# A change to a kernel

A Trainium2 kernel in raw Bass. Each change is traced through the code before it is run; then its result is given, and at the end why.

## The inputs

From the reference program:

~~~python
kernel_name = 'mk_conv_attn_hybrid_d2_conv_nchw256_r4_55dfe7'
~~~

The reference program's inputs, by name, type and shape:

~~~text
x: float32 [32, 64, 56, 56]
L0_conv_weight: float32 [64, 64, 3, 3]
L1_attn_W_q: float32 [64, 32]
L1_attn_W_k: float32 [64, 32]
L1_attn_W_v: float32 [64, 32]
L1_attn_W_o: float32 [32, 64]
L1_attn_b_o: float32 [64]
L1_ffn_Wr: float32 [64, 8]
L1_ffn_br: float32 [8]
L1_ffn_W1: float32 [8, 64, 64]
L1_ffn_b1: float32 [8, 64]
L1_ffn_g1: float32 [8, 64]
L1_ffn_be1: float32 [8, 64]
L1_ffn_m1: float32 [8, 64]
L1_ffn_v1: float32 [8, 64]
L1_ffn_W2: float32 [8, 64, 64]
L1_ffn_b2: float32 [8, 64]
L1_ffn_g2: float32 [8, 64]
L1_ffn_be2: float32 [8, 64]
L1_ffn_m2: float32 [8, 64]
L1_ffn_v2: float32 [8, 64]
L1_ffn_Wo: float32 [8, 64, 64]
L1_ffn_bo: float32 [8, 64]
~~~

## The kernel

This version passes the check below. Parts that the changes do not touch are left out, as marked.

~~~python
import numpy as np
import concourse.bass as bass
from concourse import mybir
from contextlib import ExitStack
F32, F32R = mybir.dt.float32, mybir.dt.float32r
ALU, ACT, AX = mybir.AluOpType, mybir.ActivationFunctionType, mybir.AxisListType
P = 128
C = 64
HW = 56
PAIRS = HW // 2
HALF = PAIRS * HW
S = 2 * HALF
U = 32
HID, EXP = 64, 8
EP = EXP // 2
CH = 4
CW = HALF // CH
CP = PAIRS // CH
QC = 8
QW = HALF // QC
KB = -(-S // P)
SP = KB * P
MC = 7
MW = S // MC
KS = 3 * U
MR = 4
NMR = -(-KB // MR)
AHEAD = 5
PADW = HW + 2
RB = -(-HALF // P)
RW = RB * P
SCALE = 1.0 / float(np.sqrt(U))
N_M0 = 4 * CH + AHEAD * MR * MC + AHEAD
N_M = 4 * CH + KB * MC + NMR
STEPS = KB + 1
SLOT = QC * STEPS
DVE_LAG = 0.0
CONV_AT, NORMS_AT, STATS_AT = 3, 10, 85
def timeline(lag):
    order = []
    for c in range(QC):
        for k in range(0, KB, 2):
            order.append((c * STEPS + k, "attend", "score", (c, k)))
            if k + 1 < KB:
                order.append((c * STEPS + k + 1, "attend", "score", (c, k + 1)))
            order.append((c * STEPS + k + 3.1, "attend", "value", (c, k)))
        end, stage = ((c + 1) * STEPS, "attend") if c + 1 < QC else (0, "norms")
        order.append((end + 1.5, stage, "gather", (c,)))
        order.append((end + 4 + lag, stage, "project", (c,)))
        order += [(end + 5 + 1.4 * n + lag, stage, "divide", (c, n)) for n in range(4)]
    at = NORMS_AT
    for kind, q in (("mean", 0), ("mean", 1), ("var", 0), ("mean", 2), ("var", 1), ("mean", 3), ("var", 2), ("var", 3)):
        order.append((at + lag, "norms", kind, (q,)))
        if kind == "var":
            order.append((at + 5 + lag, "norms", "hi", (q,)))
        at += 2.5
    order += [(STATS_AT + 2.5 * m, "normalize", "stats", (m,)) for m in range(MC)]
    at = STATS_AT + 2.5 * MC
    order += [(at + 1, "normalize", "moments", ()), (at + 5 + lag, "normalize", "pair", ()), (at + 8 + lag, "normalize", "shift", ())]
    order += [(at + 12 + 4 * r + lag, "normalize", "pad", (r,)) for r in range(CH)]
    at = CONV_AT
    for kind, q in (("conv", 0), ("mean", 0), ("conv", 1), ("var", 0), ("mean", 1), ("conv", 2), ("var", 1), ("mean", 2),
                    ("conv", 3), ("var", 2), ("mean", 3), ("var", 3)):
        order.append((at + lag, "prepare", kind, (q,)))
        if kind == "var":
            order += [(at + 7 + 2 * n, "prepare", "proj", (q, n)) for n in range(4)]
        at += 3
    order += [(at + 5 + 3 * n + lag, "prepare", "values", (n,)) for n in range(2)]
    border = at + 12
    ahead = AHEAD * MR
    for b in range(KB):
        start, blocks, places, stage = (border, ahead, SLOT - 6 - border, "prepare") if b < ahead else (0.5, KB - ahead, border - 6, "attend")
        for m in range(MC):
            place = start + (b % ahead * MC + m) * places / (blocks * MC)
            order.append((place, stage, "max", (b, m)))
        if b % MR == MR - 1 or b == KB - 1:
            order.append((place + 1.3, stage, "blockmax", (b // MR,)))
            order.append((place + 2.6, stage, "negate", (b // MR,)))
            order.append((place + 4.2, stage, "row", (b // MR,)))
    return sorted(order, key=lambda entry: entry[0])
def rows_needed(c):
    return -(-(c + 1) * 2 * QW // (P * MR))
class Place:
    def __init__(self, slot, use, after):
        self.slot, self.use, self.after = slot, use, after
    def m(self, n):
        return n if self.slot is None else self.slot.count(N_M, N_M0 + n)
    def bank(self):
        return (self.use + (0 if self.slot is None else self.slot.c * N_M + N_M0)) % 2
class Image:
    def __init__(self, c, t=None):
        self.c, self.t, self.parity = c, t, c % 2
    def count(self, per, n):
        return self.c * per + n if self.t is None else self.t * (2 * per) + (self.c * per + n)
    def number(self):
        return self.c if self.t is None else self.t * 2 + self.c
def wait(engine, semaphore, value):
    if not isinstance(value, int) or value > 0:
        engine.wait_ge(semaphore, value)
def wait_apart(engine, semaphore, value, passed):
    wait(engine, semaphore, value)
    engine.sem_inc(passed, 1)
# ... lines 103 to 106 left out
        uses, after = {}, {}
        for _, stage, kind, args in order:
# ... lines 109 to 117 left out
        for _, stage, kind, args in order:
# ... lines 119 to 132 left out
def attention_phase(nc, images, x, conv_w, w_q, w_k, w_v, w_o, b_o, ident_in, block_in, pair_in, t2_dram, hi_dram, lo_dram, ident, feat):
# ... lines 134 to 136 left out
    with ctx:
        def sb(name, shape, dt=F32):
            return ctx.enter_context(nc.sbuf_tensor(name, shape, dt))
        def sem(name):
            return ctx.enter_context(nc.semaphore(name))
# ... lines 142 to 172 left out
        pb = [ctx.enter_context(nc.psum_tensor(f"bank{j}", [P, 512], F32)) for j in range(8)]
# ... lines 174 to 190 left out
        def proj_cols(tile, part, q, n):
            if n < 2:
                return tile[part, 0:S].rearrange("p (c a i) -> p c a i", a=2, i=QW)[:, q * CW // QW:(q + 1) * CW // QW, n, :]
            return tile[part, (n - 2) * HALF + q * CW:(n - 2) * HALF + (q + 1) * CW]
        def piece(tile, q):
            return tile[:, q * CW:(q + 1) * CW]
        with nc.Block() as block1:
            @block1.sync
            def _(sp):
                def load(dst, src):
                    sp.dma_start(dst, src).then_inc(loaded_w, 16)
                sp.dma_start(conv_raw[:], conv_w.rearrange("o i a b -> o i (a b)")).then_inc(conv_loaded, 16)
                load(ident[:], ident_in)
                load(block[:], block_in)
                load(pair[:], pair_in)
                for h in range(2):
                    rows = slice(h * C, (h + 1) * C)
                    for r in range(4):
                        load(wq_st[rows, r, :], w_q)
                        load(wk_st[rows, r, :], w_k)
                    load(wv_st[rows, :], w_v)
                    load(bo_col[rows, :], b_o.rearrange("(c a) -> c a", a=1))
                sp.wait_ge(fills_done, 1)
                load(wo_st[0:U, :], w_o)
                load(wo_st[C:C + U, :], w_o)
                def fetch(image):
                    n = image.number()
                    if image.c or image.t is not None:
                        sp.wait_ge(pad_hi, image.count(CH, 0))
                        sp.wait_ge(pad_lo, image.count(CH, 0))
                        sp.wait_ge(tres_ready, image.count(CH, 0))
                    src = x_flat[bass.ds(n, 1)].rearrange("i c n -> (i c) n")
                    for h in range(2):
                        sp.dma_start(xin[h * C:(h + 1) * C, :], src).then_inc(x_loaded, 16)
                    for h in range(2):
                        sp.dma_start(xpk[h * C:(h + 1) * C, :].rearrange("c (r w) -> c r w", w=HW),
                                     x_rows[bass.ds(n, 1), h].rearrange("i c r w -> (i c) r w")).then_inc(xpk_loaded, 16)
                def store(image):
                    n, par = image.number(), image.parity
                    def to(dram):
                        return dram[bass.ds(n, 1)].rearrange("i a c n -> (i a c) n")
                    sp.wait_ge(t2_ready, image.count(4 * QC, 4 * QC))
                    sp.dma_start(to(t2_dram), t2[:, par, :]).then_inc(t2_stored, 16)
                    sp.wait_ge(hi_ready, image.count(CH, CH))
                    sp.dma_start(to(hi_dram), hi[:].bitcast(F32)).then_inc(hi_stored, 16)
                    sp.wait_ge(lo_ready, image.count(CH, CH))
                    sp.dma_start(to(lo_dram), lo[:].bitcast(F32)).then_inc(lo_stored, 16)
                fetch(Image(0))
                fetch(Image(1))
                fetch(Image(2))
                store(Image(0))
                fetch(Image(3))
                store(Image(1))
                loops = (images - 4) // 2
                with sp.Fori(0, loops) as t:
                    for j in range(2):
                        fetch(Image(4 + j, t))
                        store(Image(2 + j, t))
                store(Image(images - 2))
                store(Image(images - 1))
                sp.wait_ge(t2_stored, 16 * images)
                sp.wait_ge(hi_stored, 16 * images)
                sp.wait_ge(lo_stored, 16 * images)
            @block1.gpsimd
            def _(gp):
                gp.memset(wo_st[:], 0.0).then_inc(fills_done, 1)
                gp.memset(den_st[:], 0.0)
                gp.memset(pad[:].bitcast(F32), 0.0)
                gp.memset(conv_st[:].bitcast(F32), 0.0)
                gp.memset(eps5[:], 1e-5)
                gp.memset(neg_max[:].bitcast(F32), 0.0)
                gp.memset(feat[:], 0.0)
                gp.memset(probs[:], 0.0)
                for j in range(2):
                    gp.memset(qs[j][:].bitcast(F32), 0.0)
                    gp.memset(ks[j][:].bitcast(F32), 0.0)
                    gp.memset(vs[j][:, :, 0:U], 0.0)
                    gp.memset(vs[j][:, :, U + 1:C], 0.0)
                    last = gp.memset(vs[j][:, :, U:U + 1], 1.0)
                last.then_inc(fills_done, 1)
                gp.wait_ge(fills_done, 3)
                def step(stage, kind, im, place, *a):
                    if kind == "pad":
                        r, = a
                        rows = slice(r * HW // CH, (r + 1) * HW // CH)
                        cols = slice(r * S // CH, (r + 1) * S // CH)
                        wait_apart(gp, pad_hi, im.count(CH, r + 1), pool_passed)
                        gp.tensor_scalar(xin[:, cols], xin[:, cols], gs[:, 0:1], gb[:, 0:1], ALU.mult, ALU.add).then_inc(pool_chain, 1)
                        gp.wait_ge(pool_chain, im.count(CH, 1 + r))
                        inner = pad[C:P, 1 + rows.start:1 + rows.stop, 1:1 + HW]
                        gp.tensor_tensor(inner, xin[C:P, cols].rearrange("c (h w) -> c h w", w=HW), inner.bitcast(F32), ALU.subtract).then_inc(pad_lo, 1)
                        gp.wait_ge(pad_lo, im.count(CH, r + 1))
                    elif (stage, kind) == ("prepare", "var"):
                        q, = a
                        gp.wait_ge(rstd_ready, im.count(CH, q + 1))
                        gp.tensor_tensor(piece(xn, q), piece(xn, q), rstd[:, q % 2, :], ALU.mult).then_inc(xn_ready, 1)
                        gp.wait_ge(xn_ready, im.count(CH, q + 1))
                        gp.tensor_tensor(piece(base[:, im.parity, :], q), piece(tres, q), piece(xn, q), ALU.add).then_inc(base_ready, 1)
                    elif (stage, kind) == ("norms", "var"):
                        q, = a
                        gp.wait_ge(rstd2_ready, im.count(CH, q + 1))
                        gp.tensor_tensor(piece(xn2, q), piece(xn2, q), rstd2[:, q % 2, :], ALU.mult).then_inc(xn2_ready, 1)
                        gp.wait_ge(xn2_ready, im.count(CH, q + 1))
                        gp.tensor_tensor(piece(feat, q), piece(feat, q), piece(xn2, q), ALU.add).then_inc(feat_ready, 1)
                        gp.wait_ge(hi_ready, im.count(CH, q + 1))
                        if q == 0:
                            wait(gp, lo_stored, im.count(16, 0))
                        gp.tensor_tensor(piece(lo, q), piece(xn2, q), piece(hi, q).bitcast(F32), ALU.subtract).then_inc(lo_ready, 1)
                walk(gp, images, 2.2, step)
            @block1.vector
            def _(dve):
# ... lines 302 to 310 left out
                by_tap = conv_raw[:].rearrange("o i t -> o t i")
                v.tensor_scalar(conv_neg[:], conv_raw[:], 0.0, None, ALU.is_lt).then_inc(dve_chain, 1)
                v.tensor_scalar(conv_raw[:], conv_raw[:], 0.0, None, ALU.is_gt).then_inc(dve_chain, 1)
                dve.wait_ge(dve_chain, 2)
                for h in range(2):
# ... lines 316 to 324 left out
                def step(stage, kind, im, place, *a):
                    par = im.parity
                    if kind == "max":
                        b, m = a
                        dve.wait_ge(m_done, place.m(place.use + 1))
                        v.tensor_reduce(part_max[:, b, m:m + 1], m_bank[place.bank()][:, 0:MW], AX.X, ALU.max).then_inc(m_used, 1)
                    elif kind == "blockmax":
                        r, = a
                        blocks = slice(r * MR, min((r + 1) * MR, KB))
                        dve.wait_ge(m_used, place.m(place.after))
                        v.tensor_reduce(block_max[:, blocks], part_max[:, blocks, :], AX.X, ALU.max).then_inc(negmax_ready, 1)
                    elif kind == "negate":
                        r, = a
                        blocks = slice(r * MR, min((r + 1) * MR, KB))
                        dve.wait_ge(negmax_ready, im.count(2 * NMR, 2 * r + 1))
                        v.tensor_scalar(neg_max[:, KS + blocks.start:KS + blocks.stop], block_max[:, blocks], -1.0, None, ALU.mult).then_inc(negmax_ready, 1)
                    elif kind == "row":
                        r, = a
# ... lines 343 to 345 left out
                    elif stage == "normalize":
# ... lines 347 to 351 left out
                        elif kind == "moments":
# ... lines 353 to 355 left out
                            v.tensor_copy(mv2[:, 0:1], mv[:, 0:1])
                            v.scalar_tensor_tensor(mv2[:, 1:2], mv[:, 0:1], mv[:, 0:1], mv[:, 1:2], ALU.mult, ALU.add).then_inc(moments_ready, 1)
                        elif kind == "pair":
                            dve.wait_ge(pair_done, im.count(1, 1))
# ... lines 360 to 364 left out
                        elif kind == "shift":
                            dve.wait_ge(gs_ready, im.count(1, 1))
                            v.tensor_scalar(gsq[:, 1:2], gm[:, 0:1], -1.0, None, ALU.mult).then_inc(dve_chain, 1)
                            dve.wait_ge(dve_chain, im.count(MC + 4, 2 + MC + 4))
                            v.tensor_tensor(gb[:, 0:1], gsq[:, 1:2], gs[:, 0:1], ALU.mult).then_inc(gb_ready, 1)
                    elif stage == "prepare":
                        if kind == "conv":
# ... lines 372 to 374 left out
                            dve.wait_ge(conv_done, im.count(CH, q + 1))
                            v.tensor_tensor(piece(tres, q), x0[:, 0:CW], piece(xpk, q), ALU.add).then_inc(tres_ready, 1)
                        elif kind == "mean":
                            q, = a
                            dve.wait_ge(mean_done, im.count(CH, q + 1))
                            v.tensor_tensor(piece(xn, q), piece(tres, q), x0[:, 0:CW], ALU.subtract).then_inc(cent_ready, 1)
                        elif kind == "proj":
# ... lines 382 to 387 left out
                            dve.wait_ge(part_hi, im.count(4 * CH, 4 * q + n + 1))
                            v.tensor_tensor(dst, src, dst.bitcast(F32), ALU.subtract).then_inc(m_used, 1)
                    elif kind == "project":
                        c, = a
# ... lines 392 to 394 left out
                    elif kind == "divide":
                        c, n = a
                        cols = slice(c * QW, (c + 1) * QW)
                        if n < 2:
                            half = slice(n * QW // 2, (n + 1) * QW // 2)
                            v.reciprocal(rden[:, half], x1[:, QW + half.start:QW + half.stop]).then_inc(t2_ready, 1)
                            return
                        dve.wait_ge(t2_ready, im.count(4 * QC, 4 * c + n))
                        if n == 2:
                            v.tensor_tensor(onorm[:], x1[:, 0:QW], rden[:], ALU.mult).then_inc(t2_ready, 1)
                        else:
                            v.scalar_tensor_tensor(t2[:, par, cols], onorm[:], bo_col[:, 0:1], base[:, par, cols], ALU.add, ALU.add).then_inc(t2_ready, 1)
                    elif stage == "norms" and kind == "mean":
                        q, = a
# ... lines 409 to 487 left out
            def _(pe):
# ... lines 489 to 491 left out
                for tap in range(9):
                    if tap >= 2:
                        pe.wait_ge(weights_ready, tap - 1)
                    mm(m_bank[tap % 2][:, 0:C], conv_sign[:, tap, :, :].rearrange("o h i -> o (h i)"), ident[0:C, 0:C], start=True, stop=True).then_inc(conv_turned, 1)
                pe.wait_ge(weights_ready, 9)
                pe.wait_ge(setup, 1)
                def step(stage, kind, im, place, *a):
                    par = im.parity
                    if kind == "max":
# ... lines 501 to 503 left out
                        wait(pe, m_used, place.m(place.use - 1))
                        mm(m_bank[place.bank()][:, 0:MW], qs[par][0:KS, b * P:(b + 1) * P], ks[par][0:KS, m * MW:(m + 1) * MW], start=True, stop=True).then_inc(m_done, 1)
                    elif kind == "row":
                        r, = a
# ... lines 508 to 512 left out
                    elif kind == "score":
# ... lines 514 to 518 left out
                        mm(s_bank[(c * KB + k) % 3][:, 0:2 * QW], ks[par][0:KS + 1, k * P:(k + 1) * P], qs[par][0:KS + 1, c * 2 * QW:(c + 1) * 2 * QW],
                           start=True, stop=True).then_inc(s_done, 1)
                    elif kind == "value":
                        c, k = a
# ... lines 523 to 544 left out
                    elif stage == "norms" and kind != "divide":
                        q, = a
                        if kind == "mean":
# ... lines 548 to 551 left out
                            else:
                                pe.wait_ge(rln2_ready, im.count(CH, q - 1))
                            mm(x1[:, 0:CW], block[:], piece(t2[:, par, :], q), start=True, stop=True).then_inc(mean2_done, 1)
                        elif kind == "var":
                            if q < 3:
# ... lines 557 to 559 left out
                            pe.wait_ge(sq2_ready, im.count(CH, q + 1))
                            mm(x1[:, 0:CW], block[:], sq2[:, q % 2, :], start=True, stop=True).then_inc(var2_done, 1)
                    elif kind == "pair":
                        pe.wait_ge(moments_ready, im.count(1, 1))
                        wait(pe, v_ready, im.count(2, 0))
                        mm(x0[:, 0:2], pair[:], mv2[:], start=True, stop=True).then_inc(pair_done, 1)
                    elif kind == "conv":
                        q, = a
# ... lines 568 to 578 left out
                    elif kind == "mean":
                        q, = a
                        pe.wait_ge(tres_ready, im.count(CH, q + 1))
                        if q:
                            pe.wait_ge(rln_ready, im.count(CH, q))
                        mm(x0[:, 0:CW], block[:], piece(tres, q), start=True, stop=True).then_inc(mean_done, 1)
                    elif kind == "var":
                        q, = a
# ... lines 587 to 590 left out
                        pe.wait_ge(sq_ready, im.count(CH, q + 1))
                        mm(x0[:, 0:CW], block[:], sq[:, q % 2, :], start=True, stop=True).then_inc(var_done, 1)
                    elif kind == "proj":
                        q, n = a
# ... lines 595 to 598 left out
                        rows = slice(h * C, (h + 1) * C)
                        mm(m_bank[place.bank()][:, 0:CW], weights[rows].rearrange("p r u -> p (r u)"), xn[rows, q * CW:(q + 1) * CW], start=True, stop=True).then_inc(m_done, 1)
                    elif kind == "values":
                        n, = a
# ... lines 603 to 618 left out
def rows_of(w):
    return w.rearrange("(e a) h k -> a h e k", a=2)
def expert_phase(nc, images, w_r, b_r, w1, b1, g1, be1, m1, v1, w2, b2, g2, be2, m2, v2, w3, b3, select_in,
                 t2_dram, hi_dram, lo_dram, out, ident, feat):
    out_rows = out.rearrange("i c (r a) w -> i a c r w", a=2)
    groups = images // 4
    ctx = ExitStack()
    with ctx:
        def sb(name, shape, dt=F32):
            return ctx.enter_context(nc.sbuf_tensor(name, shape, dt))
        def sem(name):
            return ctx.enter_context(nc.semaphore(name))
# ... lines 631 to 633 left out
        w1h, w1l = sb("w1h", [P, EXP * HID], F32R), sb("w1l", [P, EXP * HID], F32R)
        w2f = sb("w2f", [P, EP, P])
        w3f = sb("w3f", [P, EP, C])
        g2row, v2row, r2row, s2row = (sb(n, [P, EXP * HID]) for n in ("g2row", "v2row", "r2row", "s2row"))
        cols = {n: sb("col_" + n, [P, EP]) for n in ("b1", "g1", "be1", "m1", "v1", "b2", "g2", "be2", "m2", "v2")}
        tmp = {n: sb("tmp_" + n, [P, EP]) for n in ("l1", "r1", "s1", "d1", "p1", "c1", "l2", "r2", "s2", "d2", "p2", "c2", "n2")}
# ... lines 640 to 642 left out
        NB = 2 * RB
        logits, shifted, powers, gates = (sb(n, [P, NB, EXP]) for n in ("logits", "shifted", "powers", "gates"))
        top, total, inverse = sb("top", [P, NB]), sb("total", [P, NB]), sb("inverse", [P, NB])
        gates_t = sb("gates_t", [EXP, 2 * RW])
        gate_w = sb("gate_w", [P, EP, CW])
        bias_w = sb("bias_w", [P, CW])
        xs = sb("xs", [P, 4, CW], F32R)
        res = sb("res", [P, 2, CW])
        h1, h2 = sb("h1", [P, 2, 2, CW]), sb("h2", [P, 2, 2, CW])
        fin = sb("fin", [P, 2, CW])
        pb = [ctx.enter_context(nc.psum_tensor(f"ebank{j}", [P, 2, 512], F32)) for j in range(4)]
        bank1, bank2, bank3, bank4 = pb
        loaded, filled, cols_ready, row_ready, chain, w_ready = (sem(n) for n in ("loaded2", "filled2", "cols_ready", "rows_ready2", "chain2", "w_ready2"))
        c2_ready, b3_done, logits_done, shift_ready, powers_ready, gates_ready, turned, turn_saved = (
            sem(n) for n in ("c2_ready", "b3_done", "logits_done", "shift_ready", "powers_ready", "gates_ready", "turned", "turn_saved"))
        half_done = sem("half_done")
        gate_done, gate_saved, gate_passed = sem("gate_done"), sem("gate_saved"), sem("gate_passed")
        xs_loaded, res_loaded, res_ready = sem("xs_loaded"), sem("res_loaded"), sem("res_ready")
        a_done, a_half, h1_ready, b_done, h2_ready, c_done, fin_ready, stored = (
            sem(n) for n in ("a_done", "a_half", "h1_ready", "b_done", "h2_ready", "c_done", "fin_ready", "out_stored"))
        TURN_BANKS = -(-NB // 4)
        with nc.Block() as block2:
            @block2.sync
            def _(sp):
                def load(dst, src):
                    sp.dma_start(dst, src).then_inc(loaded, 16)
                load(select[:], select_in)
                for h in range(2):
                    load(w1f[h * C:(h + 1) * C, :].rearrange("d (e h) -> d e h", h=HID), w1.rearrange("e d h -> d e h"))
                    load(wr_sb[h * C:(h + 1) * C, :], w_r)
                    load(w3f[h * C:(h + 1) * C, :, :], rows_of(w3)[h])
                    for name, src in (("b1", b1), ("g1", g1), ("be1", be1), ("m1", m1), ("v1", v1), ("b2", b2), ("g2", g2), ("be2", be2), ("m2", m2), ("v2", v2)):
                        sp.dma_start(cols[name][h * C:(h + 1) * C, :], src.rearrange("(e a) h -> a h e", a=2)[h], allow_slow_non_contiguous=True).then_inc(loaded, 16)
                load(b3f[:], b3)
                load(br_row[:], b_r.partition_broadcast(P))
                load(g2row[:], g2.rearrange("e k -> (e k)").partition_broadcast(P))
                load(v2row[:], v2.rearrange("e k -> (e k)").partition_broadcast(P))
                sp.wait_ge(filled, 1)
                for h in range(2):
                    load(w2f[h * C:(h + 1) * C, :, h * HID:(h + 1) * HID], rows_of(w2)[h])
            LOADS = 16 * (1 + 2 * 13 + 4 + 2)
            @block2.gpsimd
            def _(gp):
                gp.memset(w2f[:], 0.0).then_inc(filled, 1)
                gp.memset(c2_st[:], 0.0)
                gp.memset(eps3[:], 1e-3).then_inc(filled, 1)
            @block2.scalar
            def _(act):
                s = nc.scalar
                act.preload_act_table_set("natural_log_exp_and_others")
                act.wait_ge(loaded, LOADS)
                act.wait_ge(filled, 2)
                s.activation(tmp["l1"][:], cols["v1"][:], ACT.Ln, bias=eps3[:])
                s.activation(tmp["l2"][:], cols["v2"][:], ACT.Ln, bias=eps3[:])
                s.activation(r2row[:], v2row[:], ACT.Ln, bias=eps3[:]).then_inc(row_ready, 1)
                act.wait_ge(row_ready, 1)
                s.activation(tmp["r1"][:], tmp["l1"][:], ACT.Exp, scale=-0.5)
                s.activation(tmp["r2"][:], tmp["l2"][:], ACT.Exp, scale=-0.5)
                s.activation(s2row[:], r2row[:], ACT.Exp, scale=-0.5).then_inc(row_ready, 1)
                act.wait_ge(shift_ready, 1)
                s.activation(powers[:], shifted[:], ACT.Exp).then_inc(powers_ready, 1)
            @block2.vector
            def _(dve):
                v = nc.vector
                links = [0]
                def link(ins):
                    links[0] += 1
                    ins.then_inc(chain, 1)
                    dve.wait_ge(chain, links[0])
                dve.wait_ge(loaded, LOADS)
                dve.wait_ge(filled, 2)
                link(v.tensor_copy(w1h[:], w1f[:]))
                v.tensor_tensor(w1l[:], w1f[:], w1h[:].bitcast(F32), ALU.subtract)
                dve.wait_ge(row_ready, 2)
                for n in "12":
                    v.tensor_tensor(tmp["s" + n][:], cols["g" + n][:], tmp["r" + n][:], ALU.mult)
                    link(v.tensor_tensor(tmp["d" + n][:], cols["b" + n][:], cols["m" + n][:], ALU.subtract))
                    link(v.tensor_tensor(tmp["p" + n][:], tmp["d" + n][:], tmp["s" + n][:], ALU.mult))
                    link(v.tensor_tensor(tmp["c" + n][:], tmp["p" + n][:], cols["be" + n][:], ALU.add))
                v.tensor_scalar(tmp["n2"][:], tmp["c2"][:], -1.0, None, ALU.mult)
                link(v.tensor_tensor(s2row[:], s2row[:], g2row[:], ALU.mult))
                v.tensor_tensor(w2f[:], w2f[:], s2row[:].rearrange("p (e m) -> p e m", e=EP), ALU.mult)
                for e in range(EXP):
                    rows = slice((e % 2) * HID, (e % 2 + 1) * HID)
                    last = v.tensor_copy(c2_st[rows, e // 2, e:e + 1], tmp["c2"][rows, e // 2:e // 2 + 1])
                last.then_inc(c2_ready, 1)
                dve.wait_ge(b3_done, 1)
                v.tensor_tensor(b3w[:, 0, :], bank4[0:EXP, 0, 0:C], b3f[:], ALU.add)
                v.tensor_tensor(b3w[:, 1, :], bank4[0:EXP, 0, 0:C], b3f[:], ALU.add)
                dve.wait_ge(logits_done, 1)
                link(v.scalar_tensor_tensor(logits[:], bank4[:, 1, 0:NB * EXP].rearrange("p (b e) -> p b e", e=EXP), 1.0 / images,
                                            br_row[:].rearrange("p (b e) -> p b e", b=1).broadcast_to([P, NB, EXP]), ALU.mult, ALU.add))
                link(v.tensor_reduce(top[:], logits[:], AX.X, ALU.max))
                v.tensor_tensor(shifted[:], logits[:], top[:].rearrange("p (b e) -> p b e", e=1).broadcast_to([P, NB, EXP]), ALU.subtract).then_inc(shift_ready, 1)
                dve.wait_ge(powers_ready, 1)
                link(v.tensor_reduce(total[:], powers[:], AX.X, ALU.add))
                link(v.reciprocal(inverse[:], total[:]))
                v.tensor_tensor(gates[:], powers[:], inverse[:].rearrange("p (b e) -> p b e", e=1).broadcast_to([P, NB, EXP]), ALU.mult).then_inc(gates_ready, 1)
                for n in range(TURN_BANKS):
                    b1_, b0_ = min(4 * n + 4, NB), 4 * n
                    dve.wait_ge(turned, n + 1)
                    v.tensor_copy(gates_t[:, b0_ * P:b1_ * P], bank3[0:EXP, n % 2, 0:(b1_ - b0_) * P]).then_inc(turn_saved, 1)
            @block2.tensor
            def _(pe):
                mm = nc.tensor.matmul
                pe.wait_ge(c2_ready, 1)
                for e in range(EP):
                    last = mm(bank4[0:EXP, 0, 0:C], c2_st[:, e, :], w3f[:, e, :], start=e == 0, stop=e == EP - 1)
                last.then_inc(b3_done, 1)
                for b in range(NB):
                    if b == RB:
                        last.then_inc(half_done, 1)
                        pe.wait_ge(half_done, 1)
                    rows = slice(b // RB * C, (b // RB + 1) * C)
                    at = b % RB * P
                    last = mm(bank4[:, 1, b * EXP:(b + 1) * EXP], feat[rows, at:at + P], wr_sb[rows, :], start=True, stop=True)
                last.then_inc(logits_done, 1)
                pe.wait_ge(gates_ready, 1)
                for n in range(TURN_BANKS):
                    if n >= 2:
                        pe.wait_ge(turn_saved, n - 1)
                    for b in range(4 * n, min(4 * n + 4, NB)):
                        last = mm(bank3[0:EXP, n % 2, b % 4 * P:(b % 4 + 1) * P], gates[:, b, :], ident[:], start=True, stop=True)
                    last.then_inc(turned, 1)
        class Turn:
            def __init__(self, half, r, g=0):
                self.half, self.r, self.g = half, r, g
            def count(self, per, n):
                return self.half * (CH * groups * per) + self.r * (groups * per) + self.g * per + n
            def block_count(self, per, n):
                return self.half * (CH * per) + self.r * per + n
        def turns(engine, prologue, body):
            with engine.Fori(0, 2) as half:
                with engine.Fori(0, CH) as r:
                    if prologue is not None:
                        prologue(Turn(half, r))
                    with engine.Fori(0, groups) as g:
                        body(Turn(half, r, g))
        def part(dram, turn, j):
            return dram[bass.ds(turn.g * 4 + j, 1), bass.ds(turn.half, 1), :, bass.ds(turn.r * CW, CW)].rearrange("i a c n -> (i a c) n")
        with nc.Block() as block3:
            @block3.sync
            def _(sp):
                def body(turn):
                    for p in range(2):
                        sp.wait_ge(a_done, turn.count(2, p))
                        for j in (2 * p, 2 * p + 1):
                            sp.dma_start(xs[0:C, j, :].bitcast(F32), part(hi_dram, turn, j)).then_inc(xs_loaded, 16)
                            sp.dma_start(xs[C:P, j, :].bitcast(F32), part(lo_dram, turn, j)).then_inc(xs_loaded, 16)
                        sp.wait_ge(fin_ready, turn.count(2, p))
                        for h in range(2):
                            sp.dma_start(res[h * C:(h + 1) * C, p, :], part(t2_dram, turn, 2 * p + h)).then_inc(res_loaded, 16)
                turns(sp, None, body)
            @block3.gpsimd
            def _(gp):
                def body(turn):
                    for p in range(2):
                        gp.wait_ge(res_loaded, turn.count(64, 32 * (p + 1)))
                        if p == 0:
                            gp.wait_ge(gate_saved, turn.block_count(EP + 1, EP + 1))
                        gp.tensor_tensor(res[:, p, :], res[:, p, :], bias_w[:], ALU.add).then_inc(res_ready, 1)
                    for p in range(2):
                        gp.wait_ge(fin_ready, turn.count(2, p + 1))
                        for h in range(2):
                            dst = out_rows[bass.ds(turn.g * 4 + 2 * p + h, 1), bass.ds(turn.half, 1), :, bass.ds(turn.r * CP, CP), :]
                            gp.dma_start(dst.rearrange("i a c r w -> (i a c) r w"), fin[h * C:(h + 1) * C, p, :].rearrange("c (r w) -> c r w", w=HW)).then_inc(stored, 16)
                turns(gp, None, body)
                gp.wait_ge(stored, 16 * 2 * 2 * 2 * CH * groups)
            @block3.scalar
            def _(act):
                s = nc.scalar
                def prologue(turn):
                    act.wait_ge(fin_ready, turn.block_count(2 * groups, 0))
                    act.wait_ge(res_ready, turn.block_count(2 * groups, 0))
                    for e in range(EP + 1):
                        act.wait_ge(gate_done, turn.block_count(EP + 1, e + 1))
                        s.activation(gate_w[:, e, :] if e < EP else bias_w[:], bank4[:, e % 2, 0:CW], ACT.Copy).then_inc(gate_saved, 1)
                def body(turn):
                    for n in range(2 * EP):
                        act.wait_ge(a_half, turn.count(2 * EP, n + 1))
                        e = n % EP
                        s.activation(h1[:, n % 2, :, :], bank1[:, :, 0:CW], ACT.Relu, bias=tmp["c1"][:, e:e + 1], scale=tmp["s1"][:, e:e + 1]).then_inc(h1_ready, 1)
                turns(act, prologue, body)
            @block3.vector
            def _(dve):
                v = nc.vector
                def body(turn):
                    for n in range(2 * EP):
                        p, e = n // EP, n % EP
                        if n == 0:
                            dve.wait_ge(gate_saved, turn.block_count(EP + 1, EP))
                        dve.wait_ge(b_done, turn.count(2 * EP, n + 1))
                        v.scalar_tensor_tensor(h2[:, n % 2, :, :], bank2[:, :, 0:CW], tmp["n2"][:, e:e + 1],
                                               gate_w[:, e:e + 1, :].broadcast_to([P, 2, CW]), ALU.max, ALU.mult).then_inc(h2_ready, 1)
                        if n == EP or n == 2 * EP - 1:
                            finish(turn, (n - 1) // EP if n == EP else 1)
                def finish(turn, p):
                    dve.wait_ge(c_done, turn.count(2, p + 1))
                    dve.wait_ge(res_ready, turn.count(2, p + 1))
                    if p == 0:
                        dve.wait_ge(stored, turn.count(64, 0))
                    v.tensor_tensor(fin[:, p, :], bank3[:, p, 0:CW], res[:, p, :], ALU.add).then_inc(fin_ready, 1)
                turns(dve, None, body)
            @block3.tensor
            def _(pe):
                mm = nc.tensor.matmul
                def prologue(turn):
                    for e in range(EP + 1):
                        wait_apart(pe, gate_saved, turn.block_count(EP + 1, max(e - 1, 0)), gate_passed)
                        weights = select[:, e, :] if e < EP else b3w[:].rearrange("e a c -> e (a c)")
                        mm(bank4[:, e % 2, 0:CW], weights, gates_t[:, bass.ds(turn.half * RW + turn.r * CW, CW)], start=True, stop=True).then_inc(gate_done, 1)
                def body(turn):
                    for n in range(2 * EP + 2):
                        if n < 2 * EP:
                            p, e = n // EP, n % EP
                            if e == 0:
                                pe.wait_ge(xs_loaded, turn.count(128, 64 * (p + 1)))
                            pe.wait_ge(h1_ready, turn.count(2 * EP, n))
                            for j in range(2):
                                mm(bank1[:, j, 0:CW], w1h[:, e * P:(e + 1) * P], xs[:, 2 * p + j, :], start=True, stop=False)
                                last = mm(bank1[:, j, 0:CW], w1l[:, e * P:(e + 1) * P], xs[:, 2 * p + j, :], start=False, stop=True)
                            last.then_inc(a_half, 1)
                            if e == EP - 1:
                                pe.wait_ge(a_half, turn.count(2 * EP, n + 1))
                                pe.sem_inc(a_done, 1)
                        if 1 <= n <= 2 * EP:
                            m = n - 1
                            pe.wait_ge(h1_ready, turn.count(2 * EP, m + 1))
                            pe.wait_ge(h2_ready, turn.count(2 * EP, m))
                            for j in range(2):
                                last = mm(bank2[:, j, 0:CW], w2f[:, m % EP, :], h1[:, m % 2, j, :], start=True, stop=True)
                            last.then_inc(b_done, 1)
                        if n >= 2:
                            m = n - 2
                            p, e = m // EP, m % EP
                            if e == 0:
                                pe.wait_ge(fin_ready, turn.count(2, p))
                            pe.wait_ge(h2_ready, turn.count(2 * EP, m + 1))
                            for j in range(2):
                                last = mm(bank3[j * C:(j + 1) * C, p, 0:CW], w3f[:, e, :], h2[:, m % 2, j, :], start=e == 0, stop=e == EP - 1)
                            if e == EP - 1:
                                last.then_inc(c_done, 1)
                turns(pe, prologue, body)
def build(nc, images, x, conv_w, w_q, w_k, w_v, w_o, b_o, w_r, b_r, w1, b1, g1, be1, m1, v1,
          w2, b2, g2, be2, m2, v2, w3, b3, ident_in, block_in, pair_in, select_in, out):
    t2_dram = nc.dram_tensor("t2_dram", (images, 2, C, HALF), F32).ap()
    hi_dram = nc.dram_tensor("hi_dram", (images, 2, C, HALF), F32).ap()
    lo_dram = nc.dram_tensor("lo_dram", (images, 2, C, HALF), F32).ap()
    with nc.sbuf_tensor("ident", [P, P], F32) as ident, nc.sbuf_tensor("feat", [P, RW], F32) as feat:
        attention_phase(nc, images, x, conv_w, w_q, w_k, w_v, w_o, b_o, ident_in, block_in, pair_in, t2_dram, hi_dram, lo_dram, ident, feat)
        expert_phase(nc, images, w_r, b_r, w1, b1, g1, be1, m1, v1, w2, b2, g2, be2, m2, v2, w3, b3, select_in,
                     t2_dram, hi_dram, lo_dram, out, ident, feat)
INPUTS = ["x", "L0_conv_weight", "L1_attn_W_q", "L1_attn_W_k", "L1_attn_W_v", "L1_attn_W_o", "L1_attn_b_o", "L1_ffn_Wr", "L1_ffn_br",
          "L1_ffn_W1", "L1_ffn_b1", "L1_ffn_g1", "L1_ffn_be1", "L1_ffn_m1", "L1_ffn_v1",
          "L1_ffn_W2", "L1_ffn_b2", "L1_ffn_g2", "L1_ffn_be2", "L1_ffn_m2", "L1_ffn_v2", "L1_ffn_Wo", "L1_ffn_bo"]
def constants():
    n = np.arange(P)
    ident = np.eye(P, dtype=np.float32)
    block = (n[:, None] // C == n[None, :] // C).astype(np.float32) / C
    pair = (n[:, None] // 2 == n[None, :] // 2).astype(np.float32) / 2
    expert = 2 * np.arange(EP)[:, None] + n[None, :] // HID
    select = (np.arange(EXP)[:, None, None] == expert[None]).astype(np.float32)
    return {"ident": ident, "block": block, "pair": pair, "select": select}
def kernel(**inputs):
# ... lines 907 to 910 left out
    for name, a in [(n, inputs[n]) for n in INPUTS] + list(constants().items()):
        a = np.ascontiguousarray(a)
        arrays[f"in_{name}_dram"] = a
        args.append(nc.dram_tensor(f"in_{name}_dram", a.shape, F32, kind="ExternalInput").ap())
    shape = tuple(inputs["x"].shape)
    out = nc.dram_tensor("out_dram", shape, F32, kind="ExternalOutput").ap()
# ... lines 917 to 920 left out
~~~

## The check

Each version is built for the chip and then run in the instruction-level simulator with its race detector on. The run must end, and the outputs must be finite and agree with the reference within bounds. A version can fail by a data race, a semaphore race, a deadlock, NaN or inf, wrong values, a read of memory that it has not written, or a refusal by the build. The simulator fills memory that was never written with NaN and refuses most reads of bytes that still belong to an earlier tile.

## Change 1, to the kernel above

~~~diff
--- before.py
+++ after.py
@@ -652,14 +652,17 @@
         fin = sb("fin", [P, 2, CW])
         pb = [ctx.enter_context(nc.psum_tensor(f"ebank{j}", [P, 2, 512], F32)) for j in range(4)]
         bank1, bank2, bank3, bank4 = pb
+        b_bank = (bank2, bank4)
         loaded, filled, cols_ready, row_ready, chain, w_ready = (sem(n) for n in ("loaded2", "filled2", "cols_ready", "rows_ready2", "chain2", "w_ready2"))
         c2_ready, b3_done, logits_done, shift_ready, powers_ready, gates_ready, turned, turn_saved = (
             sem(n) for n in ("c2_ready", "b3_done", "logits_done", "shift_ready", "powers_ready", "gates_ready", "turned", "turn_saved"))
         half_done = sem("half_done")
         gate_done, gate_saved, gate_passed = sem("gate_done"), sem("gate_saved"), sem("gate_passed")
-        xs_loaded, res_loaded, res_ready = sem("xs_loaded"), sem("res_loaded"), sem("res_ready")
-        a_done, a_half, h1_ready, b_done, h2_ready, c_done, fin_ready, stored = (
-            sem(n) for n in ("a_done", "a_half", "h1_ready", "b_done", "h2_ready", "c_done", "fin_ready", "out_stored"))
+        xs_loaded, res_loaded = ([sem(f"{n}{p}") for p in range(2)] for n in ("xs_loaded", "res_loaded"))
+        res_ready = sem("res_ready")
+        a_done, a_half, h1_ready, b_done, h2_ready, c_done, fin_ready = (
+            sem(n) for n in ("a_done", "a_half", "h1_ready", "b_done", "h2_ready", "c_done", "fin_ready"))
+        stored = [sem(f"stored{p}") for p in range(2)]
         TURN_BANKS = -(-NB // 4)
         with nc.Block() as block2:
             @block2.sync
@@ -771,33 +774,37 @@
                 return self.half * (CH * groups * per) + self.r * (groups * per) + self.g * per + n
             def block_count(self, per, n):
                 return self.half * (CH * per) + self.r * per + n
-        def turns(engine, prologue, body):
+        def turns(engine, prologue, body, drain=None):
             with engine.Fori(0, 2) as half:
                 with engine.Fori(0, CH) as r:
                     if prologue is not None:
                         prologue(Turn(half, r))
-                    with engine.Fori(0, groups) as g:
-                        body(Turn(half, r, g))
+                    body(Turn(half, r, 0), False)
+                    with engine.Fori(1, groups) as g:
+                        body(Turn(half, r, g), True)
+                    if drain is not None:
+                        drain(Turn(half, r, groups))
         def part(dram, turn, j):
             return dram[bass.ds(turn.g * 4 + j, 1), bass.ds(turn.half, 1), :, bass.ds(turn.r * CW, CW)].rearrange("i a c n -> (i a c) n")
         with nc.Block() as block3:
             @block3.sync
             def _(sp):
-                def body(turn):
+                def body(turn, _):
                     for p in range(2):
                         sp.wait_ge(a_done, turn.count(2, p))
                         for j in (2 * p, 2 * p + 1):
-                            sp.dma_start(xs[0:C, j, :].bitcast(F32), part(hi_dram, turn, j)).then_inc(xs_loaded, 16)
-                            sp.dma_start(xs[C:P, j, :].bitcast(F32), part(lo_dram, turn, j)).then_inc(xs_loaded, 16)
+                            sp.dma_start(xs[0:C, j, :].bitcast(F32), part(hi_dram, turn, j)).then_inc(xs_loaded[p], 16)
+                            sp.dma_start(xs[C:P, j, :].bitcast(F32), part(lo_dram, turn, j)).then_inc(xs_loaded[p], 16)
+                    for p in range(2):
                         sp.wait_ge(fin_ready, turn.count(2, p))
                         for h in range(2):
-                            sp.dma_start(res[h * C:(h + 1) * C, p, :], part(t2_dram, turn, 2 * p + h)).then_inc(res_loaded, 16)
+                            sp.dma_start(res[h * C:(h + 1) * C, p, :], part(t2_dram, turn, 2 * p + h)).then_inc(res_loaded[p], 16)
                 turns(sp, None, body)
             @block3.gpsimd
             def _(gp):
-                def body(turn):
+                def body(turn, _):
                     for p in range(2):
-                        gp.wait_ge(res_loaded, turn.count(64, 32 * (p + 1)))
+                        gp.wait_ge(res_loaded[p], turn.count(32, 32))
                         if p == 0:
                             gp.wait_ge(gate_saved, turn.block_count(EP + 1, EP + 1))
                         gp.tensor_tensor(res[:, p, :], res[:, p, :], bias_w[:], ALU.add).then_inc(res_ready, 1)
@@ -805,9 +812,10 @@
                         gp.wait_ge(fin_ready, turn.count(2, p + 1))
                         for h in range(2):
                             dst = out_rows[bass.ds(turn.g * 4 + 2 * p + h, 1), bass.ds(turn.half, 1), :, bass.ds(turn.r * CP, CP), :]
-                            gp.dma_start(dst.rearrange("i a c r w -> (i a c) r w"), fin[h * C:(h + 1) * C, p, :].rearrange("c (r w) -> c r w", w=HW)).then_inc(stored, 16)
+                            gp.dma_start(dst.rearrange("i a c r w -> (i a c) r w"), fin[h * C:(h + 1) * C, p, :].rearrange("c (r w) -> c r w", w=HW)).then_inc(stored[p], 16)
                 turns(gp, None, body)
-                gp.wait_ge(stored, 16 * 2 * 2 * 2 * CH * groups)
+                for p in range(2):
+                    gp.wait_ge(stored[p], 16 * 2 * 2 * CH * groups)
             @block3.scalar
             def _(act):
                 s = nc.scalar
@@ -817,7 +825,7 @@
                     for e in range(EP + 1):
                         act.wait_ge(gate_done, turn.block_count(EP + 1, e + 1))
                         s.activation(gate_w[:, e, :] if e < EP else bias_w[:], bank4[:, e % 2, 0:CW], ACT.Copy).then_inc(gate_saved, 1)
-                def body(turn):
+                def body(turn, _):
                     for n in range(2 * EP):
                         act.wait_ge(a_half, turn.count(2 * EP, n + 1))
                         e = n % EP
@@ -826,23 +834,26 @@
             @block3.vector
             def _(dve):
                 v = nc.vector
-                def body(turn):
+                def body(turn, carried):
                     for n in range(2 * EP):
-                        p, e = n // EP, n % EP
+                        e = n % EP
                         if n == 0:
                             dve.wait_ge(gate_saved, turn.block_count(EP + 1, EP))
                         dve.wait_ge(b_done, turn.count(2 * EP, n + 1))
-                        v.scalar_tensor_tensor(h2[:, n % 2, :, :], bank2[:, :, 0:CW], tmp["n2"][:, e:e + 1],
+                        v.scalar_tensor_tensor(h2[:, n % 2, :, :], b_bank[n % 2][:, :, 0:CW], tmp["n2"][:, e:e + 1],
                                                gate_w[:, e:e + 1, :].broadcast_to([P, 2, CW]), ALU.max, ALU.mult).then_inc(h2_ready, 1)
-                        if n == EP or n == 2 * EP - 1:
-                            finish(turn, (n - 1) // EP if n == EP else 1)
+                        if n == 0 and carried:
+                            finish(turn, -1)
+                        if n == EP:
+                            finish(turn, 0)
                 def finish(turn, p):
                     dve.wait_ge(c_done, turn.count(2, p + 1))
                     dve.wait_ge(res_ready, turn.count(2, p + 1))
-                    if p == 0:
-                        dve.wait_ge(stored, turn.count(64, 0))
-                    v.tensor_tensor(fin[:, p, :], bank3[:, p, 0:CW], res[:, p, :], ALU.add).then_inc(fin_ready, 1)
-                turns(dve, None, body)
+                    dve.wait_ge(stored[p % 2], turn.count(32, 0 if p == 0 else -32))
+                    v.tensor_tensor(fin[:, p % 2, :], bank3[:, p % 2, 0:CW], res[:, p % 2, :], ALU.add).then_inc(fin_ready, 1)
+                def drain(turn):
+                    finish(turn, -1)
+                turns(dve, None, body, drain)
             @block3.tensor
             def _(pe):
                 mm = nc.tensor.matmul
@@ -851,38 +862,45 @@
                         wait_apart(pe, gate_saved, turn.block_count(EP + 1, max(e - 1, 0)), gate_passed)
                         weights = select[:, e, :] if e < EP else b3w[:].rearrange("e a c -> e (a c)")
                         mm(bank4[:, e % 2, 0:CW], weights, gates_t[:, bass.ds(turn.half * RW + turn.r * CW, CW)], start=True, stop=True).then_inc(gate_done, 1)
-                def body(turn):
-                    for n in range(2 * EP + 2):
-                        if n < 2 * EP:
-                            p, e = n // EP, n % EP
-                            if e == 0:
-                                pe.wait_ge(xs_loaded, turn.count(128, 64 * (p + 1)))
-                            pe.wait_ge(h1_ready, turn.count(2 * EP, n))
-                            for j in range(2):
-                                mm(bank1[:, j, 0:CW], w1h[:, e * P:(e + 1) * P], xs[:, 2 * p + j, :], start=True, stop=False)
-                                last = mm(bank1[:, j, 0:CW], w1l[:, e * P:(e + 1) * P], xs[:, 2 * p + j, :], start=False, stop=True)
-                            last.then_inc(a_half, 1)
-                            if e == EP - 1:
-                                pe.wait_ge(a_half, turn.count(2 * EP, n + 1))
-                                pe.sem_inc(a_done, 1)
-                        if 1 <= n <= 2 * EP:
-                            m = n - 1
-                            pe.wait_ge(h1_ready, turn.count(2 * EP, m + 1))
-                            pe.wait_ge(h2_ready, turn.count(2 * EP, m))
-                            for j in range(2):
-                                last = mm(bank2[:, j, 0:CW], w2f[:, m % EP, :], h1[:, m % 2, j, :], start=True, stop=True)
-                            last.then_inc(b_done, 1)
-                        if n >= 2:
-                            m = n - 2
-                            p, e = m // EP, m % EP
-                            if e == 0:
-                                pe.wait_ge(fin_ready, turn.count(2, p))
-                            pe.wait_ge(h2_ready, turn.count(2 * EP, m + 1))
-                            for j in range(2):
-                                last = mm(bank3[j * C:(j + 1) * C, p, 0:CW], w3f[:, e, :], h2[:, m % 2, j, :], start=e == 0, stop=e == EP - 1)
-                            if e == EP - 1:
-                                last.then_inc(c_done, 1)
-                turns(pe, prologue, body)
+                def layer1(turn, n):
+                    p, e = n // EP, n % EP
+                    if e == 0:
+                        pe.wait_ge(xs_loaded[p], turn.count(64, 64))
+                    pe.wait_ge(h1_ready, turn.count(2 * EP, n))
+                    for j in range(2):
+                        mm(bank1[:, j, 0:CW], w1h[:, e * P:(e + 1) * P], xs[:, 2 * p + j, :], start=True, stop=False)
+                        last = mm(bank1[:, j, 0:CW], w1l[:, e * P:(e + 1) * P], xs[:, 2 * p + j, :], start=False, stop=True)
+                    last.then_inc(a_half, 1)
+                def layer2(turn, n):
+                    pe.wait_ge(h1_ready, turn.count(2 * EP, n + 1))
+                    if n >= 0:
+                        pe.wait_ge(h2_ready, turn.count(2 * EP, max(n - 1, 0)))
+                    for j in range(2):
+                        last = mm(b_bank[n % 2][:, j, 0:CW], w2f[:, n % EP, :], h1[:, n % 2, j, :], start=True, stop=True)
+                        if j == 0 and n % EP == EP - 1:
+                            last.then_inc(a_done, 1)
+                    last.then_inc(b_done, 1)
+                def layer3(turn, n):
+                    p, e = n // EP % 2, n % EP
+                    if e == 0:
+                        pe.wait_ge(fin_ready, turn.count(2, p))
+                    pe.wait_ge(h2_ready, turn.count(2 * EP, n + 1))
+                    for j in range(2):
+                        last = mm(bank3[j * C:(j + 1) * C, p, 0:CW], w3f[:, e, :], h2[:, n % 2, j, :], start=e == 0, stop=e == EP - 1)
+                    if e == EP - 1:
+                        last.then_inc(c_done, 1)
+                def body(turn, carried):
+                    for n in range(2 * EP):
+                        layer1(turn, n)
+                        if n >= 1 or carried:
+                            layer2(turn, n - 1)
+                        if n >= 2 or carried:
+                            layer3(turn, n - 2)
+                def drain(turn):
+                    layer2(turn, -1)
+                    layer3(turn, -2)
+                    layer3(turn, -1)
+                turns(pe, prologue, body, drain)
 def build(nc, images, x, conv_w, w_q, w_k, w_v, w_o, b_o, w_r, b_r, w1, b1, g1, be1, m1, v1,
           w2, b2, g2, be2, m2, v2, w3, b3, ident_in, block_in, pair_in, select_in, out):
     t2_dram = nc.dram_tensor("t2_dram", (images, 2, C, HALF), F32).ap()
~~~

### Trace

1. The diff in order.
- `b_bank = (bank2, bank4)`: layer 2 alternates over two PSUM tensors, and bank4 is also the gate bank.
- `xs_loaded`, `res_loaded` and `stored` become lists indexed by p.
- `turns` peels trip g=0 with `carried=False`, loops g from 1 with `True`, and adds a `drain`.
- Sync: `xs` loads for p=0 and p=1 come first, then `res` loads for both. The `a_done` thresholds are unchanged.
- GpSimd: waits on the split semaphores, with a final wait per p.
- Scalar: signature only.
- Vector: reads `b_bank[n % 2]`. `finish(turn, -1)` moves after h2 of n=0 of the next trip, or into the drain.
- Tensor: body split into `layer1`, `layer2`, `layer3`, with the last three calls of a turn carried over. The separate wait on `a_half` and `pe.sem_inc(a_done, 1)` go. `a_done` now rides on the j=0 matmul of `layer2` where `n % EP == EP - 1`.

2. Split load counts. Each p gets two j values times two DMAs of 16, so 64 per turn, and `layer1` waits `turn.count(64, 64)`. In turn 0 that is 64 on each semaphore. `res` gets 2×16=32 per p, against `count(32, 32)`. `stored[p]` gets 32 per turn, and the final value 16·2·2·CH·groups equals 32·(2·CH·groups). All agree. A DMA semaphore shared by several transfers is sound here only because each wait asks for the full sum of everything issued on it, and it does.

3. Does layer 2 in bank4 collide with the prologue? The last Scalar gate read is e=4, `bank4[:, 0, 0:CW]`. The first body write to bank4 is `layer2(turn, 1)`, behind `h1_ready >= 2`. Those h1 activations follow the gate copies on Scalar, whose queue the Trainium skill calls strict FIFO, and the increment fires at completion. At the other end, the drain's `layer3(turn, -1)` waits `h2_ready` at turn.count(8, 0) with g=groups. Vector has then read every layer-2 result before the next prologue matmul. That wait closes it.

4. Does layer 2 overwrite a bank before Vector has read it? n=2 writes bank2, last used by n=0, and waits `h2_ready >= 1`. n=3 writes bank4 and waits 2, covering n=1. For n=-1 no wait is made, but its bank's previous use is n=-3. `layer3(turn, 5)` in the previous trip, at n=7, had waited for h2 of m=5, which is that use. Closed.

5. h1 and h2 slots. h1(n) is written after `a_half` of `layer1(n)`; `layer2(n-2)` was issued in trip n-1 and precedes it on the tensor queue. h2(n) is written after `b_done` of `layer2(n)` in trip n+1; `layer3(n-2)` sits in trip n. Matmuls complete in program order, as the Trainium skill states, so both readers are finished.

6. Now `a_done`, since its producer moved. The old body, at n=3, ran `layer1` work for e=3, waited for it, and did `pe.sem_inc(a_done, 1)` before the n=4 matmuls. The new producer is in `layer2`:
`if j == 0 and n % EP == EP - 1: last.then_inc(a_done, 1)`.
`body` calls `layer1(turn, n)` first, then `layer2(turn, n - 1)`. So `layer2(3)` belongs to trip n=4 and comes after `layer1(4)`.

7. Who needs `a_done` before that point? Sync at half=0, r=0, g=0:
- p=0: `wait_ge(a_done, 0)` passes, xs j=0,1 are loaded, `xs_loaded[0]` reaches 64.
- p=1: `sp.wait_ge(a_done, turn.count(2, p))` is `a_done >= 1`. The four loads counted on `xs_loaded[1]` are behind it.

Tensor, same turn:
- n=0: layer1(0), with `xs_loaded[0] >= 64` met.
- n=1: layer1(1), layer2(0). n=2: layer1(2), layer2(1), layer3(0).
- n=3: layer1(3), layer2(2), layer3(1). Here n=2 gives 2 % 4 = 2, so no `a_done`.
- n=4: `layer1(4)` has p=1, e=0 and runs `pe.wait_ge(xs_loaded[1], 64)`.

`a_done` is still 0. Its first increment is on `layer2(3)`, the next call on the same in-order instruction stream. Sync waits for `a_done >= 1`; Tensor waits for loads Sync has not issued.

8. Could another increment free it? `a_done` has no other `then_inc`, and `xs_loaded[1]` is raised only by the p=1 loads. `layer2` with n=-1 would also increment, but only at g>=1 or in the drain, both later on the tensor stream. The reorder window described for the tensor engine pulls weight loads ahead; it does not pass a later matmul around a sequencer wait. The cycle has no exit, and is independent of `groups`.

9. Do the others reach a stop too? Scalar waits for `a_half` 5, Vector for `b_done` 4 (layer2(3) never issues), and GpSimd for `res_loaded[0]`: Sync now issues `res` loads only after both xs loads, so this stays 0. All five streams stand still.

10. The same shift would bite at the turn boundary. With g=1, Sync wants `a_done >= 2` before xs p=0, while the second increment is in `layer2(turn, -1)` after `layer1(turn, 0)`. This is a second cycle of the same kind, never reached.

11. Remaining places. `finish(turn, -1)` uses `-1 % 2` = 1 for bank3, res and fin, waits `c_done` at count(2, 0), and `stored[1]` at count(32, -32). At g=1 of the first block that is 0; at g=2 it is 32, the store of turn 0. `layer3(0)` waits `fin_ready` count(2, 0) in trip 2, after `layer3(-1)` in trip 1 has raised `c_done`; no loop there. The new bank4 read takes one PSUM tensor input in fp32, legal for Vector, with shape [P, 2, CW] as in bank2.

12. Weighing. Before the stall, only trips n=0 to 4 of the first block-3 turn run, and steps 3 to 5 find their accesses ordered. The stall of step 7 occurs on every schedule: the forecast is a deadlock between `sp.wait_ge(a_done, 1)` and `pe.wait_ge(xs_loaded[1], 64)`.

Verdict before the run: it deadlocks (chance of passing: 2 in 100).

### Result

The version deadlocked.

~~~text
DeadlockException: Deadlock detected!
simulate(): machine quiescent with 7 timeline(s) still parked — deadlock:
  Core 0: SP waits for PE, PE waits for SP.
  The program has branches, so an instruction said to be still to come may never run.
  Core 0: SP is stuck at I-19236 (FusedRegOps, just before kernel.py:796): a_done (Sem181) is 0 and must be >= 1. PE I-18981 (Matmult, kernel.py:879) would add 1, but comes 6 instructions after I-18973, where PE is stuck; 3 more instructions would add to it.
  Core 0: PE is stuck at I-18973 (RegisterAlu, just before kernel.py:871): xs_loaded1 (Sem177) is 0 and must be >= 64. SP I-18328 (DMACopy, kernel.py:796) would add 16, but comes 1 instruction after I-19236, where SP is stuck; 7 more instructions would add to it.
  Core 0: PL is stuck at I-19244 (FusedRegOps, just before kernel.py:810): res_loaded0 (Sem178) is 0 and must be >= 32. SP I-18339 (DMACopy, kernel.py:801) would add 16, but comes 6 instructions after I-19236, where SP is stuck; 3 more instructions would add to it.
  Core 0: ACT is stuck at I-18643 (Activation, kernel.py:832): a_half (Sem182) is 4 and must be >= 5. PE I-18924 (Matmult, kernel.py:872) adds 1 on each pass of its loop, and PE is stuck in that loop at I-18973; 15 more instructions would add to it.
  Core 0: DVE is stuck at I-18745 (TensorScalarPtr, kernel.py:843): b_done (Sem184) is 3 and must be >= 4. PE I-18935 (Matmult, kernel.py:879) adds 1 on each pass of its loop, and PE is stuck in that loop at I-18973; 15 more instructions would add to it.
~~~

## Trying a fix

Step 7 found this. SP's line at kernel.py:796 needs a_done 1; PE is stuck before kernel.py:871 with xs_loaded1 at 0, short of 64. The increment must follow layer1(3) but precede layer1(4). The j=0 matmul of layer2(2) does, without restoring the PE wait.

~~~diff
--- before.py
+++ after.py
@@ -878,5 +878,5 @@
                     for j in range(2):
                         last = mm(b_bank[n % 2][:, j, 0:CW], w2f[:, n % EP, :], h1[:, n % 2, j, :], start=True, stop=True)
-                        if j == 0 and n % EP == EP - 1:
+                        if j == 0 and n % EP == EP - 2:
                             last.then_inc(a_done, 1)
                     last.then_inc(b_done, 1)
~~~

With EP = 4, a_done rises in layer2(2) and layer2(6), after layer1(3) and layer1(7), before the next layer1 wait. It counts two per trip and none in the drain, and in-order matmul completion covers the xs reads. The turn boundary in step 10 is cured too. The risk is a fault in the carried calls, the later bank4 reuse or split stores, unreached until now; their counts and waits close on a recount. Chance of passing: 90 in 100.

The patched version passed the check.

The pass confirms that `a_done` on `layer2(2)` and `layer2(6)` opens the cycle, and that the carried calls, the later bank4 reuse and split stores, unreached before, run clean in the simulator; the patched version was not run on a chip. The patch cures the fault with no new wait, and the change keeps its overlap. As before the change, the p=1 `xs` loads still wait for the p=0 signal of the same trip. No other place needs mending.

## Why change 1 failed

The rule that decides the case is in the code: a wait blocks everything after it on its engine, so a signal may not stand behind a wait that needs what the signal releases. In the passing kernel PE raised `a_done` at n=3, before the n=4 wait, and its own wait on `a_half` covered the `xs` reads. In the patched version the order of matmul completion covers them: the Trainium skill's TensorE page has matmuls completing in program order. A chip would hang too with the failing version; the skill's page on debugging hangs lists unsatisfiable semaphore waits as a cause. Chip: not run.

The trace in hindsight. The forecast of the deadlock was right. Steps 6 and 7 decided it, and step 8 excluded another source for `a_done`. The result confirms the values that step 9 implies. Step 10's second cycle was never reached in the failing run. By the code it is real: at g=1 Sync wants `a_done` 2 for p=0, whose increment followed `layer1(turn, 0)`. The patched version lacks it, since `layer2(6)` gives the second increment at n=7 of the trip before. The deadlock left the bank and slot orders of steps 3 to 5 unsettled; the patched version keeps those lines and passed the simulator. No deciding step rested on left-out lines.

To carry over. When a buffer-free signal is moved to a later instruction in a software-pipelined loop, check on the producing engine that no wait between the old and new place needs the loads the signal releases. Do this for the first turn and for the carried turn, since a counter shared by two halves makes one half's load depend on the other's.
